# A change to a kernel

A Trainium2 kernel in Tile for eight cores. Each change is traced through the code before it is run; then its result is given, and at the end why.

## The inputs

From the reference program:

~~~python
kernel_name = 'mk_seq_postln_d1_jaxref_r8_65a276'
~~~

The reference program's inputs, by name, type and shape, before any split over the cores:

~~~text
L0_attn_hidden: bfloat16 [8, 256, 128]
L0_attn_W_in: bfloat16 [128, 1028]
L0_attn_dt_bias: bfloat16 [4]
L0_attn_A_log: bfloat16 [4]
L0_attn_norm_weight: bfloat16 [256]
L0_attn_W_out: bfloat16 [256, 128]
L0_ffn_shared_w1: bfloat16 [128, 512]
L0_ffn_shared_b1: bfloat16 [512]
L0_ffn_shared_w2: bfloat16 [512, 128]
L0_ffn_shared_b2: bfloat16 [128]
L0_ffn_router_w: bfloat16 [128, 8]
L0_ffn_router_b: bfloat16 [8]
L0_ffn_exp_w1: bfloat16 [8, 128, 512]
L0_ffn_exp_b1: bfloat16 [8, 512]
L0_ffn_exp_w2: bfloat16 [8, 512, 128]
L0_ffn_exp_b2: bfloat16 [8, 128]
~~~

## The kernel

This version passes the check below.

~~~python
import ml_dtypes
import numpy as np
from concourse import mybir
BF = mybir.dt.bfloat16
F32 = mybir.dt.float32
I32 = mybir.dt.int32
ACT = mybir.ActivationFunctionType
ALU = mybir.AluOpType
ENG = mybir.EngineType
PI = float(np.pi)
def input_shard_spec():
    return {"L0_attn_hidden": (("core_a", "core_b", "hbm"), None, None)}
def kernel(tc, ins, outs):
    nc = tc.nc
    out = outs[0]
    g = lambda n: ins[n]
    hid, W_in = g("L0_attn_hidden"), g("L0_attn_W_in")
    PE, ACTE, DVE, POOL, SP = nc.tensor, nc.scalar, nc.vector, nc.gpsimd, nc.sync
    u = np.arange(128)
    tri_np = (u[:, None] <= u[None, :]).astype(np.float32)
    mask_np = np.where(u[None, :] < u[:, None], -1e30, 0.0)
    hsel_np = (u[:, None] // 32 == np.arange(4)[None, :]).astype(np.float32)
    cb_np = np.concatenate([tri_np, np.ones((128, 128)), mask_np, hsel_np], axis=1)
    invf = (1.0 / 10000.0 ** (np.arange(32, dtype=np.float32) / 32)) / (2 * np.pi)
    cf_np = np.tile(invf, 4)[:, None].astype(np.float32).view(ml_dtypes.bfloat16)
    cb_d = nc.inline_tensor(np.concatenate([cb_np.astype(ml_dtypes.bfloat16), cf_np], axis=1), name="cb_const")
    with (
        tc.sbuf_pool(name="w", bufs=1) as wp,
        tc.sbuf_pool(name="a", bufs=1) as ap,
        tc.sbuf_pool(name="hs", bufs=4) as hsp,
        tc.psum_pool(name="ps", bufs=1) as ps,
        tc.manual_schedule(engines={ENG.Activation, ENG.DVE, ENG.PE, ENG.Pool, ENG.SP}),
    ):
        TT, TS, STT = DVE.tensor_tensor, DVE.tensor_scalar, DVE.scalar_tensor_tensor
        act, mm = ACTE.activation, PE.matmul
        def T(shape, dt, name):
            return ap.tile(shape, dt, name=name)
        def W(shape, name):
            return wp.tile(shape, BF, name=name)
        def P(shape, dt, name, tag):
            return ps.tile(shape, dt, name=name, tag=tag)
        x = W([128, 2, 128], "x")
        SP.dma_start(out=x[:], in_=hid[0].rearrange("(c p) d -> p c d", p=128))
        cb = W([128, 390], "cb")
        win = W([128, 516], "win")
        win2 = W([128, 512], "win2")
        ACTE.dma_start(out=win[:], in_=W_in[:, 512:1028])
        SP.dma_start(out=win2[:], in_=W_in[:, 0:512])
        SP.dma_start(out=cb[:], in_=cb_d[:, :])
        ACTE.preload_act_table_set("natural_log_exp_and_others")
        identb = W([128, 128], "identb")
        POOL.memset(identb[:], 1.0)
        POOL.affine_select(out=identb[:], in_=identb[:], pattern=[[-1, 128]], compare_op=ALU.is_equal, fill=0.0, base=0, channel_multiplier=1)
        dtb = W([1, 4], "dtb")
        POOL.dma_start(out=dtb[:], in_=g("L0_attn_dt_bias")[None, :])
        alog = W([128, 4], "alog")
        POOL.dma_start(out=alog[:], in_=g("L0_attn_A_log")[None, :].to_broadcast([128, 4]))
        consts = {}
        for nm, v in (("mhalf", -0.5), ("halfpi", PI / 2), ("eps6", 1e-6), ("eps5", 1e-5)):
            t = wp.tile([128, 1], F32, name=nm)
            POOL.memset(t[:], v)
            consts[nm] = t
        mhalf, halfpi, eps6, eps5 = (consts[k] for k in ("mhalf", "halfpi", "eps6", "eps5"))
        w1t = [W([128, 1, 512], "w1s"), W([128, 4, 512], "w1a"), W([128, 4, 512], "w1b")]
        wr = [W([128, 1, 512], "wrs"), W([128, 4, 512], "wra"), W([128, 4, 512], "wrb")]
        srcs = [g("L0_ffn_shared_w1")[None, :, :], g("L0_ffn_exp_w1")[0:4], g("L0_ffn_exp_w1")[4:8]]
        bsrc = [g("L0_ffn_shared_b1")[None, :], g("L0_ffn_exp_b1")[0:4], g("L0_ffn_exp_b1")[4:8]]
        w2t = [W([128, 1, 4, 128], "w2s"), W([128, 4, 4, 128], "w2a"), W([128, 4, 4, 128], "w2b")]
        w2src = [g("L0_ffn_shared_w2")[None, :, :], g("L0_ffn_exp_w2")[0:4], g("L0_ffn_exp_w2")[4:8]]
        wout = W([128, 2, 128], "wout")
        nw = W([128, 2], "nw")
        rwp = W([128, 8], "rwp")
        rwr = W([128, 8], "rwr")
        b2 = W([9, 128], "b2")
        def load_w1(k):
            n = srcs[k].shape[0]
            SP.dma_start(out=w1t[k][0:127], in_=srcs[k][:, 0:127, :].rearrange("e d f -> d e f"))
            SP.dma_start(out=wr[k][:], in_=srcs[k][:, 127, :][None, :, :].to_broadcast([128, n, 512]))
            SP.dma_start(out=w1t[k][127:128], in_=bsrc[k][None, :, :])
        load_w1(0)
        load_w1(1)
        SP.dma_start(out=wout[:], in_=g("L0_attn_W_out").rearrange("(c p) d -> p c d", p=128))
        SP.dma_start(out=nw[:], in_=g("L0_attn_norm_weight").rearrange("(c p) -> p c", p=128))
        SP.dma_start(out=rwp[0:127, :], in_=g("L0_ffn_router_w")[0:127, :])
        SP.dma_start(out=rwr[:], in_=g("L0_ffn_router_w")[127:128, :].to_broadcast([128, 8]))
        SP.dma_start(out=rwp[127:128, :], in_=g("L0_ffn_router_b")[None, :])
        SP.dma_start(out=w2t[0][:], in_=w2src[0].rearrange("e (p j) d -> p e j d", j=4))
        load_w1(2)
        for k in (1, 2):
            SP.dma_start(out=w2t[k][:], in_=w2src[k].rearrange("e (p j) d -> p e j d", j=4))
        SP.dma_start(out=b2[0:8, :], in_=g("L0_ffn_exp_b2")[:, :])
        SP.dma_start(out=b2[8:9, :], in_=g("L0_ffn_shared_b2")[None, :])
        def w1v(e):
            return w1t[0][:, 0, :] if e == 0 else w1t[1 + (e - 1) // 4][:, (e - 1) % 4, :]
        def w2v(e):
            return w2t[0][:, 0] if e == 0 else w2t[1 + (e - 1) // 4][:, (e - 1) % 4]
        def fold(e):
            k, i = (0, 0) if e == 0 else (1 + (e - 1) // 4, (e - 1) % 4)
            eng = DVE if e == 8 else POOL
            eng.tensor_tensor(out=w1t[k][0:127, i, :], in0=w1t[k][0:127, i, :], in1=wr[k][0:127, i, :], op=ALU.subtract)
        tri256, trib = cb[:, 0:256], cb[:, 0:128]
        onesb, maskb, hsel = cb[:, 128:256], cb[:, 256:384], cb[:, 384:388]
        cf = cb[:, 388:390].bitcast(F32)
        ones_row = W([1, 128], "ones_row")
        DVE.memset(ones_row[:], 1.0)
        xT = T([128, 258], BF, "xT")
        DVE.memset(xT[:, 256:258], 0.0)
        x1T = [T([128, 128], BF, f"x1T_{c}") for c in range(2)]
        for c in range(2):
            DVE.memset(x1T[c][96:128, :], 1.0)
        xt_ps = P([128, 256], BF, "xt_ps", "b0")
        for c in range(2):
            PE.transpose(xt_ps[:, c * 128:(c + 1) * 128], x[:, c, :], identb[:])
        DVE.tensor_copy(out=xT[:, 0:256], in_=xt_ps[:])
        dt_ps = P([128, 2, 2, 4], F32, "dt_ps", "b1")
        for sh in range(2):
            for c in range(2):
                mm(dt_ps[:, sh, c, :], lhsT=xT[:, sh + c * 128: sh + c * 128 + 128], rhs=win[:, 512:516],
                   start=(sh == 0 and c == 0), stop=False, skip_group_check=True)
        mm(dt_ps[:], lhsT=ones_row[:], rhs=dtb[0:1, None, None, :].to_broadcast([1, 2, 2, 4]), start=False, stop=True, skip_group_check=True)
        pb = P([128, 2, 256], F32, "pb", "b3")
        pc = P([128, 2, 256], F32, "pc", "b4")
        px = P([128, 2, 256], F32, "px", "b5")
        pz = P([128, 2, 256], F32, "pz", "b6")
        for eo in range(2):
            mm(pb[:, eo, :], lhsT=win[:, eo:256:2], rhs=xT[:, 0:256], start=True, stop=True)
        for eo in range(2):
            mm(pc[:, eo, :], lhsT=win[:, 256 + eo:512:2], rhs=xT[:, 0:256], start=True, stop=True)
        for c in range(2):
            mm(pz[:, c, :], lhsT=win2[:, c * 128:(c + 1) * 128], rhs=xT[:, 0:256], start=True, stop=True)
        vm = T([128, 2, 2, 4], F32, "vm")
        TS(out=vm[:], in0=dt_ps[:], scalar1=40.0, scalar2=None, op0=ALU.min)
        ee = T([128, 2, 2, 4], F32, "ee")
        act(ee[:], vm[:], ACT.Exp)
        ll = T([128, 2, 2, 4], F32, "ll")
        act(ll[:], ee[:], ACT.Ln, bias=1.0)
        eA = T([128, 4], F32, "eA")
        act(eA[:], alog[:], ACT.Exp)
        ACTE.preload_act_table_set("silu_and_others")
        dth = T([128, 2, 4], BF, "dth")
        TT(out=dth[:], in0=dt_ps[:, 0], in1=ll[:, 0], op=ALU.max)
        dt = T([128, 2, 2, 4], F32, "dt")
        TT(out=dt[:], in0=dt_ps[:], in1=ll[:], op=ALU.max)
        dtl = T([128, 2, 4], BF, "dtl")
        TT(out=dtl[:], in0=dt[:, 0], in1=dth[:], op=ALU.subtract)
        eAb = eA[:, None, :].to_broadcast([128, 2, 4])
        dta = T([128, 2, 4], BF, "dta")
        STT(out=dta[:], in0=dt[:, 0], scalar=-1.0, in1=eAb, op0=ALU.mult, op1=ALU.mult)
        ndta = T([128, 2, 4], BF, "ndta")
        TT(out=ndta[:], in0=dt[:, 0], in1=eAb, op=ALU.mult)
        cum = [P([128, 128], F32, f"cum{c}", ["b2", "b0"][c]) for c in range(2)]
        for c in range(2):
            steps = [(t, b) for t in (dth, dtl) for b in range(c + 1)]
            for n, (t, b) in enumerate(steps):
                for h in range(4):
                    mm(cum[c][32 * h:32 * h + 32, :], lhsT=t[:, b, h:h + 1].to_broadcast([128, 32]), rhs=(trib if b == c else onesb),
                       start=(n == 0), stop=(n == len(steps) - 1), skip_group_check=True, tile_position=(0, 32 * h))
        bc = T([128, 2, 4, 128], BF, "bc")
        DVE.tensor_copy(out=bc[:, :, 0:2, :].rearrange("p c e t -> p e c t"), in_=pb[:].rearrange("p e (c t) -> p e c t", c=2))
        act(bc[:, :, 2:4, :].rearrange("p c e t -> p e c t"), pc[:].rearrange("p e (c t) -> p e c t", c=2), ACT.Copy)
        sz = T([128, 2, 256], BF, "sz")
        act(sz[:], pz[:], ACT.Silu)
        sn = [T([128, 128], BF, f"sn{c}") for c in range(2)]
        cs = [T([128, 128], BF, f"cs{c}") for c in range(2)]
        S2PI = 2 * PI * (1 - 2.0 ** -22)
        ki = [T([128, 128], I32, f"ki{c}") for c in range(2)]
        fr = [T([128, 128], F32, f"fr{c}") for c in range(2)]
        fa = [T([128, 128], F32, f"fa{c}") for c in range(2)]
        for c in range(2):
            TS(out=ki[c][:], in0=cum[c][:], scalar1=cf, scalar2=None, op0=ALU.mult)
        for c in range(2):
            STT(out=fr[c][:], in0=cum[c][:], scalar=cf, in1=ki[c][:], op0=ALU.mult, op1=ALU.subtract)
            act(sn[c][:], fr[c][:], ACT.Sin, scale=S2PI)
            STT(out=fa[c][:], in0=fr[c][:], scalar=-1.0, in1=fr[c][:], op0=ALU.mult, op1=ALU.max)
            act(cs[c][:], fa[c][:], ACT.Sin, scale=-S2PI, bias=halfpi[:, 0:1])
        ACTE.preload_act_table_set("natural_log_exp_and_others")
        for c in range(2):
            mm(px[:, c, :], lhsT=xT[:, c * 128:(c + 1) * 128], rhs=win2[:, 256:512], start=True, stop=True)
        D = T([128, 3, 4, 128], BF, "D")
        q_ps = P([128, 2, 4], F32, "q_ps", "b2")
        prod = T([128, 2, 2, 128], BF, "prod")
        def decay(k, tag):
            sb, tb = ((0, 0), (0, 1), (1, 1))[k]
            da = P([128, 4, 128], F32, f"da{k}", tag)
            steps = [(trib, ndta[:, sb, :, None].to_broadcast([128, 4, 128]))]
            if sb == tb:
                steps.append((identb[:], maskb[:, None, :].to_broadcast([128, 4, 128])))
            else:
                steps.append((onesb, dta[:, sb, :, None].to_broadcast([128, 4, 128])))
            for n, (l, r) in enumerate(steps):
                mm(da[:], lhsT=l, rhs=r, start=(n == 0), stop=False, skip_group_check=True)
            for h in range(4):
                mm(da[:, h, :], lhsT=dta[:, tb, h:h + 1].to_broadcast([128, 128]), rhs=trib, start=False, stop=(h == 3), skip_group_check=True)
            return da
        def rope_products(c):
            p1 = T([128, 4, 128], BF, f"p1_{c}")
            p2 = T([128, 4, 128], BF, f"p2_{c}")
            TT(out=p2[:], in0=bc[:, c], in1=sn[c][:, None, :].to_broadcast([128, 4, 128]), op=ALU.mult)
            TT(out=p1[:], in0=bc[:, c], in1=cs[c][:, None, :].to_broadcast([128, 4, 128]), op=ALU.mult)
            return p1, p2
        er = T([128, 2, 2, 128], BF, "er")
        orr = T([128, 2, 2, 128], BF, "orr")
        def rope_sums(c, p1, p2):
            TT(out=er[:, c], in0=p1[:, 0::2, :], in1=p2[:, 1::2, :], op=ALU.subtract)
            TT(out=orr[:, c], in0=p2[:, 0::2, :], in1=p1[:, 1::2, :], op=ALU.add)
        def qprod():
            for c in range(2):
                POOL.tensor_tensor(out=prod[:, c], in0=bc[:, c, 0:2, :], in1=bc[:, c, 2:4, :], op=ALU.mult)
            for c in range(2):
                for eo in range(2):
                    mm(q_ps[:, c, :], lhsT=prod[:, c, eo, :], rhs=hsel, start=(c == 0 and eo == 0), stop=(eo == 1), skip_group_check=True)
        whh = T([128, 2, 4], F32, "whh")
        gq = T([128, 2, 4], F32, "gq")
        xw = T([128, 2, 4, 64], BF, "xw")
        xg = T([128, 2, 4, 64], BF, "xg")
        def weigh(c, dst, wt):
            TT(out=dst[:, c], in0=px[:, c, :].rearrange("p (h q) -> p h q", h=4), in1=wt[:, c, :, None].to_broadcast([128, 4, 64]), op=ALU.mult)
        da0 = decay(0, "b7")
        qprod()
        da1 = decay(1, "b0")
        POOL.tensor_tensor(out=whh[:], in0=dt[:, 0], in1=dt[:, 1], op=ALU.add)
        POOL.tensor_scalar(out=whh[:], in0=whh[:], scalar1=0.5, scalar2=None, op0=ALU.mult)
        pA = rope_products(0)
        rope_sums(0, *pA)
        STT(out=gq[:], in0=q_ps[:], scalar=-0.5, in1=dt[:, 1], op0=ALU.mult, op1=ALU.mult)
        pB = rope_products(1)
        M = T([128, 3, 4, 128], BF, "M")
        s = [P([128, 3, 128], F32, f"s{h}", ["b3", "b4", "b6", "b1"][h]) for h in range(4)]
        def scores(sb, t0, t1, col):
            for k, t in enumerate((er, orr)):
                for h in range(4):
                    rs = slice(32 * h, 32 * h + 32)
                    mm(s[h][:, col:col + t1 - t0, :], lhsT=t[rs, sb, 0, :], rhs=t[rs, t0:t1, 1, :], start=(k == 0), stop=(k == 1), skip_group_check=True, tile_position=(32 * h, 0))
        fold(0)
        fold(1)
        scores(0, 0, 1, 0)
        weigh(0, xw, whh)
        weigh(0, xg, gq)
        act(D[:, 0], da0[:], ACT.Exp)
        act(D[:, 1], da1[:], ACT.Exp)
        yT = [P([128, 2, 128], F32, f"yT{c}", ["b7", "b5"][c]) for c in range(2)]
        def y_first(c):
            for pr in range(2):
                mm(yT[c][:, pr, :], lhsT=xg[:, c, 2 * pr:2 * pr + 2, :], rhs=identb[:], start=(pr == 0), stop=False, skip_group_check=True)
        def y_add(c, blk, sb, h, stop):
            po = slice(64 * (h % 2), 64 * (h % 2) + 64)
            mm(yT[c][po, h // 2, :], lhsT=xw[:, sb, h, :], rhs=M[:, blk, h, :], start=False, stop=stop, skip_group_check=True)
        da2 = decay(2, "b2")
        act(D[:, 2], da2[:], ACT.Exp)
        y_first(0)
        for h in range(4):
            TT(out=M[:, 0, h, :], in0=s[h][:, 0, :], in1=D[:, 0, h, :], op=ALU.mult)
        for h in range(4):
            y_add(0, 0, 0, h, True)
        nwf = wp.tile([128, 2], F32, name="nwf")
        POOL.tensor_copy(out=nwf[:], in_=nw[:])
        wo = W([128, 2, 128], "wo")
        for k in range(2):
            act(wo[:, k, :], wout[:, k, :], ACT.Copy, scale=nwf[:, k:k + 1])
        fold(2)
        MB = lambda h: TT(out=M[:, 1:3, h, :], in0=s[h][:, 1:3, :], in1=D[:, 1:3, h, :], op=ALU.mult)
        yg = [T([128, 2, 128], BF, f"yg{c}") for c in range(2)]
        sq = [T([128, 2, 128], BF, f"sq{c}") for c in range(2)]
        o_ps = [P([128, 128], F32, f"o{c}", ["b0", "b5"][c]) for c in range(2)]
        ss_ps = [P([128, 1], F32, f"ss{c}", ["b2", "b0"][c]) for c in range(2)]
        small = lambda nm: T([128, 1], F32, nm)
        r1 = [T([128, 128], F32, f"r1{c}") for c in range(2)]
        x1b = [T([128, 128], BF, f"x1b{c}") for c in range(2)]
        def gate(c):
            TT(out=yg[c][:], in0=yT[c][:], in1=sz[:, :, c * 128:(c + 1) * 128], op=ALU.mult)
        def oproj(c):
            for k in range(2):
                mm(o_ps[c][:], lhsT=yg[c][:, k, :], rhs=wo[:, k, :], start=(k == 0), stop=(k == 1))
            for k in range(2):
                mm(ss_ps[c][:], lhsT=sq[c][:, k, :], rhs=onesb[:, 0:1], start=(k == 0), stop=(k == 1))
        def rsqrt_act(src, scale, eps, nm):
            l, r = small("l" + nm), small("r" + nm)
            act(l[:], src, ACT.Ln, scale=scale, bias=eps[:, 0:1])
            act(r[:], l[:], ACT.Exp, scale=-0.5)
            return r
        def rsqrt_pool(src, scale, eps, nm):
            l, r = small("l" + nm), small("r" + nm)
            TS(out=l[:], in0=src, scalar1=scale, scalar2=eps, op0=ALU.mult, op1=ALU.add)
            POOL.tensor_tensor(out=r[:], in0=l[:], in1=mhalf[:], op=ALU.pow)
            return r
        def stats(src, nm):
            st, mv = T([128, 6], F32, f"st{nm}"), T([128, 2], F32, f"mv{nm}")
            DVE.bn_stats(out=st[:], in_=src)
            DVE.bn_aggr(out=mv[:], in_=st[:])
            return mv
        def norm(out_, src, mv, r):
            TS(out=out_, in0=src, scalar1=mv[:, 0:1], scalar2=r[:, 0:1], op0=ALU.subtract, op1=ALU.mult)
        def resid(c, r):
            STT(out=r1[c][:], in0=o_ps[c][:], scalar=r[:, 0:1], in1=x[:, c], op0=ALU.mult, op1=ALU.add)
        def tr(c, tag):
            xp = P([128, 128], BF, f"x1t{c}", tag)
            PE.transpose(xp[:], x1b[c][:], identb[:])
            DVE.tensor_copy(out=x1T[c][0:127, :], in_=xp[0:127, :])
        TT(out=er[:, 1], in0=pB[0][:, 0::2, :], in1=pB[1][:, 1::2, :], op=ALU.subtract)
        gate(0)
        act(sq[0][:], yg[0][:], ACT.Square)
        TT(out=orr[:, 1], in0=pB[1][:, 0::2, :], in1=pB[0][:, 1::2, :], op=ALU.add)
        oproj(0)
        scores(0, 1, 2, 1)
        scores(1, 1, 2, 2)
        rr = rsqrt_act(ss_ps[0][:], 1.0 / 256, eps6, "ra")
        weigh(1, xw, whh)
        resid(0, rr)
        mv = stats(r1[0][:], "a")
        rr = rsqrt_act(mv[:, 1:2], 1.0, eps5, "la")
        ACTE.preload_act_table_set("gelu_and_others")
        MB(0)
        norm(x1b[0][:], r1[0][:], mv, rr)
        MB(1)
        tr(0, "b2")
        weigh(1, xg, gq)
        MB(2)
        MB(3)
        fold(3)
        POOL.tensor_tensor(out=rwp[0:127, :], in0=rwp[0:127, :], in1=rwr[0:127, :], op=ALU.subtract)
        for e in (4, 5, 6, 7):
            fold(e)
        acc = [T([128, 128], F32, f"acc{c}") for c in range(2)]
        every = [wp.tile([64, 8, 256], BF, name=f"every{c}") for c in range(2)]
        items = [(c, e) for c in range(2) for e in range(9)]
        hts = {}
        cbn, cbb = {}, {}
        ybank = {}
        def ffn1(i):
            c, e = items[i]
            hp = P([128, 4, 128], F32, f"h_{c}_{e}", ["b3", "b4", "b6"][i % 3])
            for j in range(4):
                mm(hp[:, j, :], lhsT=w1v(e)[:, j::4], rhs=x1T[c][:], start=True, stop=True)
            ht = hsp.tile([128, 4, 128], BF, name=f"ht_{c}_{e}", tag="ht")
            act(ht[:], hp[:], ACT.Gelu)
            hts[i] = ht
        def ffn2(i):
            c, e = items[i]
            if i % 2 == 0:
                ybank[0] = P([128, 2, 128], F32, f"y_{i}", ["b7", "b2", "b1"][(i // 2) % 3])
            yp = ybank[0][:, i % 2, :]
            ht = hts.pop(i)
            for j in range(4):
                mm(yp, lhsT=ht[:, j, :], rhs=w2v(e)[:, j, :], start=(j == 0), stop=(j == 3))
            def add():
                if e == 0:
                    TT(out=acc[c][:], in0=yp, in1=x1b[c][:], op=ALU.add)
                else:
                    STT(out=acc[c][:], in0=yp, scalar=cbn[c][:, e - 1:e], in1=acc[c][:], op0=ALU.mult, op1=ALU.add)
            return add
        def router1(c):
            lg = P([128, 8], F32, f"lg{c}", "b0")
            mm(lg[:], lhsT=x1T[c][:], rhs=rwp[:], start=True, stop=True)
            mx = T([128, 8], F32, f"mx{c}")
            DVE.max(out=mx[:], in_=lg[:])
            df = T([128, 8], F32, f"df{c}")
            TS(out=df[:], in0=lg[:], scalar1=mx[:, 0:1], scalar2=None, op0=ALU.subtract)
            th = T([128, 8], F32, f"th{c}")
            act(th[:], df[:], ACT.Tanh, scale=0.5)
            return lg, mx, th
        def router2(c, lg, mx, th):
            om = T([128, 8], F32, f"om{c}")
            TS(out=om[:], in0=th[:], scalar1=-1.0, scalar2=1.0, op0=ALU.mult, op1=ALU.add)
            DVE.reciprocal(out=om[:], in_=om[:])
            zz, se, dn, rc = small(f"zz{c}"), small(f"se{c}"), small(f"dn{c}"), small(f"rc{c}")
            ex = T([128, 8], F32, f"ex{c}")
            STT(out=ex[:], in0=th[:], scalar=1.0, in1=om[:], op0=ALU.add, op1=ALU.mult, accum_out=zz[:])
            em = T([128, 8], F32, f"em{c}")
            STT(out=em[:], in0=lg[:], scalar=mx[:, 1:2], in1=ex[:], op0=ALU.is_ge, op1=ALU.mult, accum_out=se[:])
            STT(out=dn[:], in0=zz[:], scalar=1e-9, in1=se[:], op0=ALU.mult, op1=ALU.add)
            DVE.reciprocal(out=rc[:], in_=dn[:])
            cn = T([128, 8], F32, f"cn{c}")
            TS(out=cn[:], in0=em[:], scalar1=rc[:, 0:1], scalar2=None, op0=ALU.mult)
            cx = T([128, 9], BF, f"cx{c}")
            POOL.memset(cx[:, 8:9], 1.0)
            DVE.tensor_copy(out=cx[:, 0:8], in_=cn[:])
            cbn[c], cbb[c] = cn, cx
        ct = [T([9, 128], BF, f"ct{c}") for c in range(2)]
        def bias2a(c):
            ctp = P([9, 128], BF, f"ctp{c}", "b0")
            PE.transpose(ctp[:], cbb[c][:], identb[:])
            DVE.tensor_copy(out=ct[c][:], in_=ctp[:])
        def bias2b(c):
            by = P([128, 128], F32, f"by{c}", "b0")
            mm(by[:], lhsT=ct[c][:], rhs=b2[:], start=True, stop=True)
            TT(out=acc[c][:], in0=by[:], in1=acc[c][:], op=ALU.add)
        mine = [T([128, 128], BF, f"mine{c}") for c in range(2)]
        def send(c):
            with tc.collective(replica_groups=[list(range(8))], shared_outs=[every[c][:]], sems=1) as col:
                (recv,) = col.sems
                col.remote_dma_broadcast_einops(every[c][:], mine[c][:], remote_sem=recv, repeat="R (a b) f -> S a R (b f)", sizes={"b": 2})
                col.wait_inc(recv, 16, acquire=[every[c][:]])
            SP.dma_start(out=out[:, c * 128:(c + 1) * 128, :].rearrange("r (a b) d -> a r (b d)", b=2), in_=every[c][:])
        adds = {}
        st = {}
        def step(i):
            if i + 2 < len(items):
                ffn1(i + 2)
            adds[i] = ffn2(i)
        ffn1(0)
        ffn1(1)
        mk_th = router1(0)
        y_first(1)
        for h in range(4):
            y_add(1, 1, 0, h, False)
            y_add(1, 2, 1, h, True)
        step(0)
        gate(1)
        router2(0, *mk_th)
        step(1)
        act(sq[1][:], yg[1][:], ACT.Square)
        fold(8)
        adds[0]()
        step(2)
        oproj(1)
        rr = rsqrt_pool(ss_ps[1][:], 1.0 / 256, 1e-6, "rb")
        adds[1]()
        step(3)
        adds[2]()
        resid(1, rr)
        mv = stats(r1[1][:], "b")
        rr = rsqrt_pool(mv[:, 1:2], 1.0, 1e-5, "lb")
        adds[3]()
        step(4)
        step(5)
        norm(x1b[1][:], r1[1][:], mv, rr)
        tr(1, "b5")
        adds[4]()
        adds[5]()
        step(6)
        bias2a(0)
        step(7)
        bias2b(0)
        adds[6]()
        adds[7]()
        step(8)
        mk_th = router1(1)
        step(9)
        adds[8]()
        mv = stats(acc[0][:], "fa")
        rr = rsqrt_pool(mv[:, 1:2], 1.0, 1e-5, "fa")
        router2(1, *mk_th)
        adds[9]()
        step(10)
        step(11)
        norm(mine[0][:], acc[0][:], mv, rr)
        send(0)
        adds[10]()
        adds[11]()
        step(12)
        bias2a(1)
        step(13)
        bias2b(1)
        adds[12]()
        adds[13]()
        step(14)
        step(15)
        adds[14]()
        adds[15]()
        ACTE.preload_act_table_set("natural_log_exp_and_others")
        step(16)
        adds[16]()
        step(17)
        adds[17]()
        mv = stats(acc[1][:], "fb")
        rr = rsqrt_act(mv[:, 1:2], 1.0, eps5, "fb")
        norm(mine[1][:], acc[1][:], mv, rr)
        send(1)
~~~

## The check

Each version is built for the chip and then run in the instruction-level simulator with its race detector on. The run must end, and the outputs must be finite and agree with the reference within bounds. A version can fail by a data race, a semaphore race, a deadlock, NaN or inf, wrong values, a read of memory that it has not written, or a refusal by the build. The simulator fills memory that was never written with NaN and refuses most reads of bytes that still belong to an earlier tile. Tile gives a tile its slot at its first write; tiles of one tag take their slots in the order in which the code first writes them, while other ready work may be reordered; a deadlock over slots is found when the kernel is built.

## Change 1, to the kernel above

~~~diff
--- before.py
+++ after.py
@@ -108,10 +108,21 @@
         x1T = [T([128, 128], BF, f"x1T_{c}") for c in range(2)]
         for c in range(2):
             DVE.memset(x1T[c][96:128, :], 1.0)
+        mvx, mx2 = [], []
+        def xstats(c):
+            st = T([128, 6], F32, f"stx{c}")
+            DVE.bn_stats(out=st[:], in_=x[:, c, :])
+            mv = T([128, 2], F32, f"mvx{c}")
+            DVE.bn_aggr(out=mv[:], in_=st[:])
+            m2 = T([128, 1], F32, f"mx2{c}")
+            TS(out=m2[:], in0=mv[:, 0:1], scalar1=2.0, scalar2=None, op0=ALU.mult)
+            mvx.append(mv)
+            mx2.append(m2)
         xt_ps = P([128, 256], BF, "xt_ps", "b0")
         for c in range(2):
             PE.transpose(xt_ps[:, c * 128:(c + 1) * 128], x[:, c, :], identb[:])
         DVE.tensor_copy(out=xT[:, 0:256], in_=xt_ps[:])
+        xstats(0)
         dt_ps = P([128, 2, 2, 4], F32, "dt_ps", "b1")
         for sh in range(2):
             for c in range(2):
@@ -216,6 +227,7 @@
         def weigh(c, dst, wt):
             TT(out=dst[:, c], in0=px[:, c, :].rearrange("p (h q) -> p h q", h=4), in1=wt[:, c, :, None].to_broadcast([128, 4, 64]), op=ALU.mult)
         da0 = decay(0, "b7")
+        fold(0)
         qprod()
         da1 = decay(1, "b0")
         POOL.tensor_tensor(out=whh[:], in0=dt[:, 0], in1=dt[:, 1], op=ALU.add)
@@ -231,7 +243,6 @@
                 for h in range(4):
                     rs = slice(32 * h, 32 * h + 32)
                     mm(s[h][:, col:col + t1 - t0, :], lhsT=t[rs, sb, 0, :], rhs=t[rs, t0:t1, 1, :], start=(k == 0), stop=(k == 1), skip_group_check=True, tile_position=(32 * h, 0))
-        fold(0)
         fold(1)
         scores(0, 0, 1, 0)
         weigh(0, xw, whh)
@@ -271,6 +282,7 @@
         def oproj(c):
             for k in range(2):
                 mm(o_ps[c][:], lhsT=yg[c][:, k, :], rhs=wo[:, k, :], start=(k == 0), stop=(k == 1))
+        def sumsq(c):
             for k in range(2):
                 mm(ss_ps[c][:], lhsT=sq[c][:, k, :], rhs=onesb[:, 0:1], start=(k == 0), stop=(k == 1))
         def rsqrt_act(src, scale, eps, nm):
@@ -290,35 +302,62 @@
             return mv
         def norm(out_, src, mv, r):
             TS(out=out_, in0=src, scalar1=mv[:, 0:1], scalar2=r[:, 0:1], op0=ALU.subtract, op1=ALU.mult)
-        def resid(c, r):
+        def ostats(c):
+            mvo = stats(o_ps[c][:], f"o{c}")
+            junk = T([128, 128], BF, f"junk{c}")
+            sxo = small(f"sxo{c}")
+            STT(out=junk[:], in0=o_ps[c][:], scalar=2.0 / 128, in1=x[:, c, :], op0=ALU.mult, op1=ALU.mult, accum_out=sxo[:])
+            nc2 = small(f"nc2{c}")
+            STT(out=nc2[:], in0=mvo[:, 0:1], scalar=mx2[c][:, 0:1], in1=sxo[:], op0=ALU.mult, op1=ALU.subtract)
+            return mvo, nc2
+        def varsum(c, r, mvo, nc2):
+            t1, var = small(f"t1{c}"), small(f"var{c}")
+            STT(out=t1[:], in0=mvo[:, 1:2], scalar=r[:, 0:1], in1=nc2[:], op0=ALU.mult, op1=ALU.subtract)
+            STT(out=var[:], in0=t1[:], scalar=r[:, 0:1], in1=mvx[c][:, 1:2], op0=ALU.mult, op1=ALU.add)
+            return var
+        def resid(c, r, mvo):
             STT(out=r1[c][:], in0=o_ps[c][:], scalar=r[:, 0:1], in1=x[:, c], op0=ALU.mult, op1=ALU.add)
+            m = small(f"m1{c}")
+            STT(out=m[:], in0=mvo[:, 0:1], scalar=r[:, 0:1], in1=mvx[c][:, 0:1], op0=ALU.mult, op1=ALU.add)
+            return m
+        fill_n = [0]
+        def fill(n, tag):
+            f = P([128, 512], F32, f"fill{fill_n[0]}", tag)
+            fill_n[0] += 1
+            for _ in range(n):
+                mm(f[:], lhsT=identb[:], rhs=win2[:], start=True, stop=True)
         def tr(c, tag):
             xp = P([128, 128], BF, f"x1t{c}", tag)
             PE.transpose(xp[:], x1b[c][:], identb[:])
             DVE.tensor_copy(out=x1T[c][0:127, :], in_=xp[0:127, :])
+        fill(2, "b2")
         TT(out=er[:, 1], in0=pB[0][:, 0::2, :], in1=pB[1][:, 1::2, :], op=ALU.subtract)
         gate(0)
         act(sq[0][:], yg[0][:], ACT.Square)
         TT(out=orr[:, 1], in0=pB[1][:, 0::2, :], in1=pB[0][:, 1::2, :], op=ALU.add)
         oproj(0)
         scores(0, 1, 2, 1)
+        sumsq(0)
         scores(1, 1, 2, 2)
         rr = rsqrt_act(ss_ps[0][:], 1.0 / 256, eps6, "ra")
+        mvo = ostats(0)
         weigh(1, xw, whh)
-        resid(0, rr)
-        mv = stats(r1[0][:], "a")
-        rr = rsqrt_act(mv[:, 1:2], 1.0, eps5, "la")
+        var = varsum(0, rr, *mvo)
+        m1 = resid(0, rr, mvo[0])
+        rr = rsqrt_act(var[:], 1.0, eps5, "la")
         ACTE.preload_act_table_set("gelu_and_others")
+        fill(6, "b2")
         MB(0)
-        norm(x1b[0][:], r1[0][:], mv, rr)
+        TS(out=x1b[0][:], in0=r1[0][:], scalar1=m1[:, 0:1], scalar2=rr[:, 0:1], op0=ALU.subtract, op1=ALU.mult)
         MB(1)
         tr(0, "b2")
         weigh(1, xg, gq)
         MB(2)
         MB(3)
         fold(3)
+        fold(4)
         POOL.tensor_tensor(out=rwp[0:127, :], in0=rwp[0:127, :], in1=rwr[0:127, :], op=ALU.subtract)
-        for e in (4, 5, 6, 7):
+        for e in (5, 6, 7):
             fold(e)
         acc = [T([128, 128], F32, f"acc{c}") for c in range(2)]
         every = [wp.tile([64, 8, 256], BF, name=f"every{c}") for c in range(2)]
@@ -336,7 +375,9 @@
             hts[i] = ht
         def ffn2(i):
             c, e = items[i]
-            if i % 2 == 0:
+            if i == 17:
+                ybank[0] = P([128, 2, 128], F32, f"y_{i}", "b5")
+            elif i % 2 == 0:
                 ybank[0] = P([128, 2, 128], F32, f"y_{i}", ["b7", "b2", "b1"][(i // 2) % 3])
             yp = ybank[0][:, i % 2, :]
             ht = hts.pop(i)
@@ -360,21 +401,28 @@
             return lg, mx, th
         def router2(c, lg, mx, th):
             om = T([128, 8], F32, f"om{c}")
-            TS(out=om[:], in0=th[:], scalar1=-1.0, scalar2=1.0, op0=ALU.mult, op1=ALU.add)
-            DVE.reciprocal(out=om[:], in_=om[:])
             zz, se, dn, rc = small(f"zz{c}"), small(f"se{c}"), small(f"dn{c}"), small(f"rc{c}")
             ex = T([128, 8], F32, f"ex{c}")
+            em = T([128, 8], F32, f"em{c}")
+            cn = T([128, 8], F32, f"cn{c}")
+            cx = T([128, 9], BF, f"cx{c}")
+            cbn[c], cbb[c] = cn, cx
+            POOL.memset(cx[:, 8:9], 1.0)
+            TS(out=om[:], in0=th[:], scalar1=-1.0, scalar2=1.0, op0=ALU.mult, op1=ALU.add)
+            yield
+            DVE.reciprocal(out=om[:], in_=om[:])
+            yield
             STT(out=ex[:], in0=th[:], scalar=1.0, in1=om[:], op0=ALU.add, op1=ALU.mult, accum_out=zz[:])
-            em = T([128, 8], F32, f"em{c}")
+            yield
             STT(out=em[:], in0=lg[:], scalar=mx[:, 1:2], in1=ex[:], op0=ALU.is_ge, op1=ALU.mult, accum_out=se[:])
+            yield
             STT(out=dn[:], in0=zz[:], scalar=1e-9, in1=se[:], op0=ALU.mult, op1=ALU.add)
+            yield
             DVE.reciprocal(out=rc[:], in_=dn[:])
-            cn = T([128, 8], F32, f"cn{c}")
+            yield
             TS(out=cn[:], in0=em[:], scalar1=rc[:, 0:1], scalar2=None, op0=ALU.mult)
-            cx = T([128, 9], BF, f"cx{c}")
-            POOL.memset(cx[:, 8:9], 1.0)
-            DVE.tensor_copy(out=cx[:, 0:8], in_=cn[:])
-            cbn[c], cbb[c] = cn, cx
+            TS(out=cx[:, 0:8], in0=em[:], scalar1=rc[:, 0:1], scalar2=None, op0=ALU.mult)
+            yield
         ct = [T([9, 128], BF, f"ct{c}") for c in range(2)]
         def bias2a(c):
             ctp = P([9, 128], BF, f"ctp{c}", "b0")
@@ -399,68 +447,82 @@
             adds[i] = ffn2(i)
         ffn1(0)
         ffn1(1)
-        mk_th = router1(0)
+        lmt = router1(0)
+        r2 = router2(0, *lmt)
         y_first(1)
         for h in range(4):
             y_add(1, 1, 0, h, False)
             y_add(1, 2, 1, h, True)
+        gate(1)
+        TT(out=sq[1][:], in0=yg[1][:], in1=yg[1][:], op=ALU.mult)
         step(0)
-        gate(1)
-        router2(0, *mk_th)
+        oproj(1)
+        sumsq(1)
+        xstats(1)
+        next(r2)
+        rr = rsqrt_pool(ss_ps[1][:], 1.0 / 256, 1e-6, "rb")
+        next(r2)
+        mvo = ostats(1)
+        next(r2)
         step(1)
-        act(sq[1][:], yg[1][:], ACT.Square)
+        next(r2)
+        next(r2)
+        next(r2)
+        var = varsum(1, rr, *mvo)
+        next(r2)
+        rr2 = rsqrt_pool(var[:], 1.0, 1e-5, "lb")
+        m1 = resid(1, rr, mvo[0])
+        adds[0]()
+        adds[1]()
+        step(2)
+        TS(out=x1b[1][:], in0=r1[1][:], scalar1=m1[:, 0:1], scalar2=rr2[:, 0:1], op0=ALU.subtract, op1=ALU.mult)
+        step(3)
+        step(4)
+        tr(1, "b5")
         fold(8)
-        adds[0]()
-        step(2)
-        oproj(1)
-        rr = rsqrt_pool(ss_ps[1][:], 1.0 / 256, 1e-6, "rb")
-        adds[1]()
-        step(3)
         adds[2]()
-        resid(1, rr)
-        mv = stats(r1[1][:], "b")
-        rr = rsqrt_pool(mv[:, 1:2], 1.0, 1e-5, "lb")
         adds[3]()
-        step(4)
         step(5)
-        norm(x1b[1][:], r1[1][:], mv, rr)
-        tr(1, "b5")
+        lmt = router1(1)
+        r2 = router2(1, *lmt)
         adds[4]()
+        next(r2)
+        step(6)
+        next(r2)
         adds[5]()
-        step(6)
+        next(r2)
         bias2a(0)
+        next(r2)
         step(7)
         bias2b(0)
+        next(r2)
         adds[6]()
+        next(r2)
         adds[7]()
+        next(r2)
         step(8)
-        mk_th = router1(1)
         step(9)
         adds[8]()
         mv = stats(acc[0][:], "fa")
+        adds[9]()
         rr = rsqrt_pool(mv[:, 1:2], 1.0, 1e-5, "fa")
-        router2(1, *mk_th)
-        adds[9]()
         step(10)
+        bias2a(1)
         step(11)
+        bias2b(1)
+        adds[10]()
         norm(mine[0][:], acc[0][:], mv, rr)
         send(0)
-        adds[10]()
         adds[11]()
-        step(12)
-        bias2a(1)
-        step(13)
-        bias2b(1)
-        adds[12]()
-        adds[13]()
-        step(14)
-        step(15)
-        adds[14]()
-        adds[15]()
+        for i in (12, 14):
+            step(i)
+            step(i + 1)
+            adds[i]()
+            adds[i + 1]()
         ACTE.preload_act_table_set("natural_log_exp_and_others")
         step(16)
+        step(17)
         adds[16]()
-        step(17)
         adds[17]()
         mv = stats(acc[1][:], "fb")
         rr = rsqrt_act(mv[:, 1:2], 1.0, eps5, "fb")
~~~

### Trace

1. Hunks in order.
- `xstats(c)`: new SBUF tiles `stx`, `mvx`, `mx2`, filled on DVE; called for c=0 after the `xT` copy.
- `fold(0)` moves up before `qprod()` on Pool (`w1s`, `wrs`).
- `oproj` is split and `sumsq` writes `ss_ps[c]` (tags b2, b0).
- `ostats`, `varsum` and a new `resid` compute the variance from `o_ps` (b0, b5). `fill` writes scratch tiles in b2.
- The first-half tail is reordered: `sumsq(0)` sits between two score groups, `fill(2)` and `fill(6)` are added, and `fold(4)` comes earlier.
- `ffn2`: i=17 takes its own tile in b5.
- `router2` becomes a generator with seven yields.
- The main sequence is reordered: gate(1), oproj(1), sumsq(1), `next(r2)` calls, tr(1), router1(1), bias2a/b.

2. Algebra of `varsum`. Is the variance of r·o + x right? `sxo` is the sum of (2/128)·o·x, which is 2·E[ox]. `nc2` = mean_o·2·mean_x − sxo = −2cov. `t1` = var_o·r + 2cov, and `var` = t1·r + var_x. `m1` = mean_o·r + mean_x. All correct. `mvx` is indexed by c and appended for 0, then 1; `xstats(1)` precedes `ostats(1)`, so index 1 exists when read. Each new DVE op has at most one PSUM tensor input (`o_ps` against SBUF `x`), so its operands are legal.

3. Generator counts. Yields follow om, reciprocal, ex, em, dn, rc, and cn/cx: seven. For c=0: one `next` after `xstats(1)`, one after `rsqrt_pool`, one after `ostats(1)`, three after `step(1)`, one after `varsum`: seven. For c=1: after adds[4], step(6), adds[5], bias2a(0), bias2b(0), adds[6], adds[7]: seven. No StopIteration. `adds[1]()` reads `cn0` after the seventh, and `adds[10]` reads `cn1` likewise. `cbb[0]` is complete before `bias2a(0)`. These close.

4. Bank b2, bufs=1. The first-write order is cum0, q_ps, da2, fill0, ss0, fill1, x1t0, y_2, y_8, y_14. Does fill0 block? It needs da2 released by `act(D[:, 2], da2[:], ACT.Exp)`, which ACT issues before the `wo` copies and depends on nothing later. ss0 follows fill0, which no one reads. fill1 needs ss0's reader, the Ln in `rsqrt_act(ss_ps[0][:], ...)`; PE has by then issued `scores(1, 1, 2, 2)`, and the Ln depends only on `sumsq(0)`. x1t0 follows fill1. No cycle here.

5. Banks b7, b1, b5. b7: yT0 is read by gate(0), then y_0; y_6 comes at step(6), after adds[0] and adds[1]. b1: y_4 at step(4) follows s3, whose last reader is MB(3); y_10 at step(10) follows adds[4], adds[5]. y_8 in b2 at step(8) follows adds[2], adds[3]. b5: px, yT1, o1, x1t1, y_17. `gate(1)` precedes oproj(1) on DVE, and o1's last reader `resid(1, ...)` precedes `tr(1, "b5")`. y_17 uses only `[:, 1, :]` of its new tile. These do not block.

6. Bank b0, first half. Relevant first-write order: o0, then lg0 (`lg = P([128, 8], F32, f"lg{c}", "b0")` in router1(0)), then ss1 (`ss_ps` tags `["b2", "b0"]`, first written in `sumsq(1)`). o0's readers `ostats(0)` and `resid(0)` are on DVE long before, so lg0 gets the bank. When does lg0 give it back? Its readers are the max, the df subtraction, and in router2 `STT(out=em[:], in0=lg[:], ...)`, which lies after the third yield and so runs at the fourth `next(r2)`.

7. Run DVE from router1(0) on: max, df, gate(1), sq[1], `xstats(1)`, next 1 (om), then `rsqrt_pool(ss_ps[1][:], ...)`, whose first instruction is a DVE `TS` reading `src`. After it come next 2 (reciprocal), `ostats(1)`, next 3 (ex), step(1), next 4 (em reads lg0).
- PE: `sumsq(1)` must wait for lg0's release, since b0 has one slot and lg0 was written earlier in code.
- lg0's release waits for em on DVE.
- em stands behind the `TS` on ss1 in DVE order, and that `TS` waits for the matmuls of `sumsq(1)`.

The cycle is sumsq(1) → em → TS(ss1) → sumsq(1).

8. Could something break the cycle? Could em move ahead? `tc.manual_schedule(engines={... ENG.DVE, ENG.PE ...})` names DVE and PE, so their order is taken as the written one; the hand interleaving of `next(r2)` relies on that. The Trainium skill states that the VectorE queue is strict FIFO, so at run time nothing passes the blocked `TS`. Could lg0 and ss1 share the bank? The pool is `bufs=1` and PSUM tiles are padded to a bank; tags b0 to b7 already take all eight. No hunk alters either tag. In the old order `router2(0, *mk_th)` ran whole before `oproj(1)`, so em preceded the `TS` on ss1; the change removes that ordering.

9. Second half, same bank. lg1 (b0) is written by router1(1) after step(5). `bias2a(0)` then writes ctp0 in b0 by a PE transpose, and its DVE `tensor_copy` from ctp0 is issued after next 3 and before next 4. The em reading lg1 is next 4. The same cycle recurs: transpose waits for em, em stands behind the copy, the copy waits for the transpose. It is independent of the first and met later.

10. Remaining places. `fold(8)` on DVE comes after tr(1) and before step(6), which issues ffn1(8); in time. `bias2b(1)` adds to acc[1] after adds[9] has set it. Stats on acc[0] follow adds[8] and bias2b(0). `x1b1` is written before tr(1) and read by adds[9]. Nothing else is found.

11. Weighing. The values and counts hold. The b0 cycle of steps 6 to 8 follows from the written order and does not depend on timing; step 9 repeats it. The only doubt is whether the scheduler may lift em past the `TS` despite the manual schedule, whose inner workings are not printed. The forecast is a slot deadlock on b0 between lg0 and ss1, found as the kernel is built.

Verdict before the run: it deadlocks (chance of passing: 7 in 100).

### Result

The version deadlocked.

~~~text
concourse.bass_interp.DeadlockException: Deadlock detected!
Tile ss1_366 (needed by I-502, InstMatmult from kernel.py::287) is waiting for a slot of tag 'b0' of pool 'ps' (bufs=1); all of that tag's slots are held by lg0_468.
If the tiles on a line above must be live at the same time, raise bufs= for their tag or give some of them another tag.
Core 0, ins I-503, InstMatmult from kernel.py::287 deadlocked waiting for instruction I-502, InstMatmult from kernel.py::287 to start in instruction I-503
Core 0, ins I-523, InstTensorScalarPtr from kernel.py::295 deadlocked waiting for instruction I-503, InstMatmult from kernel.py::287 to complete in instruction I-523
Core 0, ins I-524, InstTensorTensor from kernel.py::296 deadlocked waiting for instruction I-523, InstTensorScalarPtr from kernel.py::295 to complete in instruction I-524
Core 0, ins I-525, InstReciprocal from kernel.py::413 deadlocked waiting for instruction I-523, InstTensorScalarPtr from kernel.py::295 to start in instruction I-525
Core 0, ins I-528, InstBNStats from kernel.py::300 deadlocked waiting for instruction I-525, InstReciprocal from kernel.py::413 to start in instruction I-528
Core 0, ins I-529, InstBNStatsAggregate from kernel.py::301 deadlocked waiting for instruction I-528, InstBNStats from kernel.py::300 to complete in instruction I-529
Core 0, ins I-532, InstTensorScalarPtr from kernel.py::309 deadlocked waiting for instruction I-528, InstBNStats from kernel.py::300 to start in instruction I-532
Core 0, ins I-532, InstTensorScalarPtr from kernel.py::309 deadlocked waiting for instruction I-529, InstBNStatsAggregate from kernel.py::301 to start in instruction I-532
Core 0, ins I-534, InstTensorScalarPtr from kernel.py::311 deadlocked waiting for instruction I-532, InstTensorScalarPtr from kernel.py::309 to complete in instruction I-534
Core 0, ins I-534, InstTensorScalarPtr from kernel.py::311
~~~

## Trying a fix

Steps 6 to 8 found this fault: ss1_366, needed by I-502, waits for the 'b0' slot held by lg0_468, and I-523 is the blocked `TS` in front of em. A repair needs another free bank for ss1; b2 is free there. Step 9's second cycle also needs mending.

~~~diff
--- before.py
+++ after.py
@@ -274,5 +274,5 @@
         sq = [T([128, 2, 128], BF, f"sq{c}") for c in range(2)]
         o_ps = [P([128, 128], F32, f"o{c}", ["b0", "b5"][c]) for c in range(2)]
-        ss_ps = [P([128, 1], F32, f"ss{c}", ["b2", "b0"][c]) for c in range(2)]
+        ss_ps = [P([128, 1], F32, f"ss{c}", "b2") for c in range(2)]
         small = lambda nm: T([128, 1], F32, nm)
         r1 = [T([128, 128], F32, f"r1{c}") for c in range(2)]
@@ -492,6 +492,6 @@
         adds[5]()
         next(r2)
+        next(r2)
         bias2a(0)
-        next(r2)
         step(7)
         bias2b(0)
~~~

In b2, ss1 falls between x1t0, whose copy in `tr(0, "b2")` is earlier on DVE, and y_2, whose first write in `step(2)` follows the `TS` that reads ss1. With the fourth `next(r2)` ahead of `bias2a(0)`, em reads lg1 before the copy of ctp0, and the count stays seven. The risk is a later slot cycle or a numerical miss that the deadlock hid; the remaining first writes were followed bank by bank and close. Chance of passing: 88 in 100.

The patched version passed the check.

The run confirms that the two edits together give a version that builds and passes; it was not run on a chip. It tests neither edit alone, so the reordering of `bias2a(0)` is not proven necessary by a run. The patch cures the fault. It gives up little: `ss1` now shares b2 with `x1t0` and y_2, and the ctp0 copy comes behind em on DVE. Tag b1, between `s3` and y_4, is another place for `ss1`. Nor does a repair need another bank, as the text before the run has it: with the first four `next(r2)` put before `rsqrt_pool(ss_ps[1][:], ...)`, em would precede the `TS` on ss1 and the first cycle would be gone; that order was not run.

## Why change 1 failed

The rule is the slot rule under "The check": with `bufs=1`, a tile's first write waits until the tag's earlier tile is released, so that tile's last read must not stand behind a reader of the new tile on an engine that keeps its written order. In the old kernel `router2(0, *mk_th)` ran whole before `oproj(1)`, and `bias2a(0)` ran before `router1(1)`, so neither pair of tiles could meet in this way.

On a chip. The build stops while the instructions are being ordered, so no program exists and nothing reaches a chip.

The trace in hindsight. Steps 6 and 7 decided it, and both hold. Step 8 rested on a reading of `tc.manual_schedule`, whose workings are not printed; the message supports it, since the reciprocal of the second `next(r2)` waits for the blocked `TS` to start. The second cycle, in step 9, was not run on its own: the patched version has the fourth `next(r2)` before `bias2a(0)`, so its pass does not show what would happen without that edit.

To carry over. When a function is split into a generator and interleaved with other work on the same in-order engine, find the last read of each single-slot tile it holds, and check that no earlier instruction on that engine waits, directly or through another engine, for the next tile of the same tag.
